# A change to a kernel

A Trainium2 kernel in raw Bass. Each change is traced through the code before it is run; then its result is given, and at the end why.

## The inputs

From the reference program:

~~~python
kernel_name = 'mk_adaln_d1_jaxref_r8_ef8d47'
~~~

The reference program's inputs, by name, type and shape:

~~~text
L0_attn_x: float32 [16, 256, 128]
L0_attn_inW_f: float32 [512, 128]
L0_attn_convW_f: float32 [256, 1, 4]
L0_attn_convB_f: float32 [256]
L0_attn_xpW_f: float32 [40, 256]
L0_attn_dtW_f: float32 [256, 8]
L0_attn_dtB_f: float32 [256]
L0_attn_Alog_f: float32 [256, 16]
L0_attn_Dp_f: float32 [256]
L0_attn_outW_f: float32 [128, 256]
L0_attn_inW_b: float32 [512, 128]
L0_attn_convW_b: float32 [256, 1, 4]
L0_attn_convB_b: float32 [256]
L0_attn_xpW_b: float32 [40, 256]
L0_attn_dtW_b: float32 [256, 8]
L0_attn_dtB_b: float32 [256]
L0_attn_Alog_b: float32 [256, 16]
L0_attn_Dp_b: float32 [256]
L0_attn_outW_b: float32 [128, 256]
L0_ffn_router_w: float32 [8, 128]
L0_ffn_w1: float32 [8, 128, 256]
L0_ffn_w2: float32 [8, 256, 128]
L0_c: float32 [16, 128]
L0_wmod: float32 [128, 768]
~~~

## The kernel

This version passes the check below. Parts that the changes do not touch are left out, as marked.

~~~python
import concourse.bass as bass
from concourse import mybir
from contextlib import ExitStack
F32 = mybir.dt.float32
BF16 = mybir.dt.bfloat16
U32 = mybir.dt.uint32
ALU = mybir.AluOpType
ACT = mybir.ActivationFunctionType
P = 128
BATCH, SEQ, DM = 16, 256, 128
DI, NS, DTR, TAPS = 256, 16, 8, 4
ND = DI // P
NE, FH = 8, 256
KF = FH // P
CB = 2
CT = CB * SEQ
NCH = BATCH // CB
TT = CT // P
W = ND * CT
PAD = SEQ + 1
WP = ND * CB * PAD
NSTEP = 2 * NS
RING = 4
HB = 4
LEAD = 3
DPARTS = 3
GB = 6
GS = 4
EPS = 1e-5
NORM = 2 * TT + 6
XR = 2 * NS + DTR
FIELDS = [("ident", P), ("iota8", NE),
          ("inw", 2 * 2 * DI), ("xpw", 2 * ND * XR), ("dtw", 2 * DI), ("convw", 2 * ND * TAPS), ("convb", 2 * ND),
          ("dtb", 2 * ND), ("alog", 2 * ND * NS), ("dp", 2 * ND), ("rw", NE),
          ("outw", 2 * ND * DM), ("w1", NE * FH), ("w2", NE * KF * DM)]
AT, NW = {}, 0
for _name, _n in FIELDS:
    AT[_name] = (NW, NW + _n)
    NW += _n
EARLY = AT["rw"][1]
BANK_USES = {
    "stage": ["xiB0", "out", "dtB0", "xiF0", "dtF0"],
    "stage2": ["xiB1", "attT", "dtB1", "xiF1", "dtF1"],
    "ps_h": ["zB0", "xdB", "ln2T", "ffn0", "ffn1", "ffn2", "ffn3", "ffn4", "ffn5", "zF0", "xdF", "ffn6", "ffn7"],
    "ps_h1": ["zB1", "ln1T", "ffn0", "ffn1", "ffn2", "ffn3", "ffn4", "ffn5", "zF1", "ffn6", "ffn7"]}
EVERY_USE = [use for uses in BANK_USES.values() for use in uses]
AFTER = ["out", "attT", "ln2T", "router"] + [f"ffn{e}" for e in range(NE)]
BEFORE_F = ["ln1T", "xiF0", "xiF1", "zF0", "zF1", "xdF", "dtF0", "dtF1"]
def build(nc, x_l, modpack, wpack, bc_rows, out_l):
    ctx = ExitStack()
    with ctx:
        def sb(name, shape, dt=F32):
            return ctx.enter_context(nc.sbuf_tensor(name, shape, dt))
        def pb(name, shape=(P, CT), dt=F32):
            return ctx.enter_context(nc.psum_tensor(name, list(shape), dt))
        def sem(name):
            return ctx.enter_context(nc.semaphore(name))
        wt = sb("wt", [P, NW])
        def field(name):
            return wt[:, AT[name][0]:AT[name][1]]
# ... lines 61 to 83 left out
        var = sb("var", [P, TT])
        newton = sb("newton", [P, TT])
        rstd = sb("rstd", [P, TT])
# ... lines 87 to 107 left out
        att = sb("att", [P, CT])
# ... lines 109 to 111 left out
        var2 = sb("var2", [P, TT])
        newton2 = sb("newton2", [P, TT])
        rstd2 = sb("rstd2", [P, TT])
        shift2 = sb("shift2", [P, TT])
        xn2 = sb("xn2", [P, TT, DM])
# ... lines 117 to 129 left out
        stage, stage2 = pb("stage"), pb("stage2")
        pair = [stage, stage2]
        ps_h = pb("ps_h")
        ps_h1 = pb("ps_h1")
        h_pair = [ps_h, ps_h1]
        ps_o = [pb("ps_o0"), pb("ps_o1")]
        def seqs(buf, r):
            return buf[:, r, :].rearrange("p (k b t) -> p k b t", k=ND, b=CB)[:, :, :, 0:SEQ]
# ... lines 138 to 143 left out
        ln1_s, xn_done, ln1_full, hT_done = sem("ln1_s"), sem("xn_done"), sem("ln1_full"), sem("hT_done")
# ... lines 145 to 156 left out
        ln2_s, xn2_done, ln2_full, h2T_done = sem("ln2_s"), sem("xn2_done"), sem("ln2_full"), sem("h2T_done")
# ... lines 158 to 164 left out
        seed1, seed2 = sem("seed1"), sem("seed2")
# ... lines 166 to 225 left out
            def iteration(i, first=False, after=True, before=True, ends=True):
                for s in range(NSTEP):
                    load_b(NSTEP * i + s, 2 * i + s // NS, s // NS, s % NS, s if first else RING,
                           last=(not before and s == NSTEP - 1))
                    load_c(NSTEP * i + s, s // NS, s % NS, s if first else RING)
                    if s == 0 and before:
                        sp.wait_ge(xn_done, TT * (i + 1))
                        load_x_in(i + 1)
                    elif s == 6 and ends:
                        store(i - 2)
                    elif s == 10:
                        store_rows(2 * i + 1, 1)
                    elif s == 7 and after:
                        load_x1(i - 1)
                    elif s == 24 and before:
                        store_rows(2 * i + 2, 0)
# ... lines 242 to 257 left out
        def _(pe):
# ... lines 259 to 268 left out
            def zz(q, d, k, c):
                pe.wait_ge(hT_done, CB * (c + 1))
                nc.tensor.matmul(h_pair[k][:], inw[:, d, DI + k * P:DI + (k + 1) * P], hT[:],
                                 start=True, stop=True).then_inc(z_full, 1)
# ... lines 273 to 277 left out
            def dt(q, d, k):
                pe.wait_ge(xdbl_done, q + 1)
                nc.tensor.matmul(pair[k][:], dtw[32:32 + DTR, d, k * P:(k + 1) * P], xdbl[32:32 + DTR, :],
                                 start=True, stop=True).then_inc(dt_full, 1)
            def nsum(t, q, n, first=False):
                pe.wait_ge(hc_done, t + 1)
                if n == 0 and not first:
                    pe.wait_ge(y_read, ND * q)
                for k in range(ND):
                    last = nc.tensor.matmul(ps_y[k][:], ident, hc[:, n % HB, k, :], start=(n == 0), stop=(n == NS - 1))
                last.then_inc(summed, 1)
# ... lines 289 to 297 left out
            def ln2T(c):
                pe.wait_ge(xn2_done, TT * (c + 1))
                transpose_tiles(ps_h, xn2[:].rearrange("p s d -> p (s d)")).then_inc(ln2_full, 1)
            def router(c):
                pe.wait_ge(h2T_done, CB * (c + 1))
                if not (isinstance(c, int) and c == 0):
                    pe.wait_ge(comb_s, NE * TT * c)
                for s in range(TT):
                    last = nc.tensor.matmul(ps_o[0][:, s * NE:(s + 1) * NE], h2T[:, s * P:(s + 1) * P], rw,
                                            start=True, stop=True)
                last.then_inc(router_full, 1)
            def hidden0(c, e):
                nc.tensor.matmul(ps_h[:], w1[:, e, 0:P], h2T[:], start=True, stop=True).then_inc(h_full, 1)
            def hidden1(c, e):
                nc.tensor.matmul(ps_h1[:], w1[:, e, P:2 * P], h2T[:], start=True, stop=True).then_inc(h_full, 1)
            def expert_out(c, e, first=False):
                pe.wait_ge(gelu_done, NE * c + e + 1)
                if e == 0:
                    pe.wait_ge(logits_done, c + 1)
                if not first:
                    pe.wait_ge(comb_s, NE * TT * c + TT * (e - 1))
                for s in range(TT):
                    for k in range(KF):
                        last = nc.tensor.matmul(ps_o[e % 2][:, s * DM:(s + 1) * DM], g[:, e % GB, k, s * P:(s + 1) * P],
                                                w2[:, e, k, :], start=(k == 0), stop=(k == KF - 1))
                last.then_inc(o_full, 1)
            def side(use, i, skip, before):
                c = i - 1
                if use.startswith("eo"):
                    e = int(use[2:])
                    expert_out(c, e, first=(e < 2 and isinstance(i, int) and i == 1))
                    return
                if use.startswith("xd"):
                    wait_bank(pe, "ps_h", use, i, skip, before)
                    xd(2 * i + (1 if use == "xdB" else 2), 1 if use == "xdB" else 0)
                    return
                if use.startswith("ffn"):
                    wait_bank(pe, "ps_h", use, i, skip, before)
                    hidden0(c, int(use[3:]))
                if use.startswith("ffn"):
                    wait_bank(pe, "ps_h1", use, i, skip, before)
                    hidden1(c, int(use[3:]))
                    return
                if use == "router":
                    router(c)
                    return
                wait_bank(pe, [bank for bank in BANK_USES if use in BANK_USES[bank]][0], use, i, skip, before)
                if use == "out":
                    outproj(c)
                elif use == "attT":
                    attT(c)
                elif use == "ln2T":
                    ln2T(c)
                elif use == "ln1T":
                    ln1T(i + 1)
                else:
                    back = "B" in use
                    d, q, cc = (1, 2 * i + 1, i) if back else (0, 2 * i + 2, i + 1)
                    k = int(use[-1])
                    if use.startswith("xi"):
                        xi(q, d, k, cc)
                    elif use.startswith("z"):
                        zz(q, d, k, cc)
                    else:
                        dt(q, d, k)
            PE_SIDE = {0: ["xiB0", "xiB1"], 1: ["zB0", "zB1"], 3: ["out"], 4: ["xdB"], 5: ["ln1T", "attT", "dtB0"],
                       6: ["dtB1"], 8: ["xiF0", "xiF1"], 9: ["ln2T"], 10: ["router", "ffn0"], 11: ["ffn1"], 12: ["ffn2"],
                       13: ["ffn3"], 14: ["ffn4"], 15: ["ffn5"], 16: ["zF0", "zF1"], 17: ["eo0"], 18: ["eo1"],
                       19: ["xdF"], 20: ["dtF0", "dtF1"], 21: ["eo2", "ffn6"], 22: ["eo3", "ffn7"],
                       26: ["eo4"], 27: ["eo5"], 28: ["eo6"], 29: ["eo7"]}
            def iteration(i, before, skip=(), first=False):
                q0 = 2 * i
                for s in range(NSTEP):
                    t = NSTEP * i + s
                    if s > 0:
                        nsum(t - 1, q0 + (s - 1) // NS, (s - 1) % NS, first=(first and s == 1))
                    elif not first:
                        nsum(t - 1, q0 - 1, NS - 1)
                    for use in PE_SIDE.get(s, []):
                        if use not in skip:
                            side(use, i, skip, before)
            pe.wait_ge(silu_c_done, 1)
            for j in range(6):
                last = nc.tensor.matmul(stage[:, j * BATCH:(j + 1) * BATCH],
                                        wmod[:, j * DM:(j + 1) * DM], silu_c[:], start=True, stop=True)
            last.then_inc(mod_full, 1)
            for r in range(BATCH // 4):
                if r:
                    pe.wait_ge(gb_s, r)
                for j in range(4):
                    b = 4 * r + j
                    last = nc.tensor.matmul(ps_h[:, j * DM:(j + 1) * DM], silu_c[:, b:b + 1].to_broadcast([P, P]),
                                            wmod[:, 5 * DM:6 * DM], start=True, stop=True)
                last.then_inc(gb_full, 1)
            pe.wait_ge(gb_s, BATCH // 4)
            pe.wait_ge(w_early, 16)
            pe.wait_ge(mods_s, 1)
            for use in BEFORE_F:
                side(use, -1, [x for x in EVERY_USE if x not in BEFORE_F],
                     {"stage": (mods_s, 1), "stage2": (mods_s, 1), "ps_h": (gb_s, BATCH // 4), "ps_h1": None})
            pe.wait_ge(w_late, 16)
            def last_uses(i, skip=()):
                kept = {bank: [x for x in uses if x not in skip] for bank, uses in BANK_USES.items()}
                return {bank: reader(bank, uses[-1], i) if uses else None for bank, uses in kept.items()}
            iteration(0, last_uses(-1, AFTER), skip=AFTER + [f"eo{e}" for e in range(NE)], first=True)
            iteration(1, last_uses(0, AFTER))
            with pe.Fori(2, NCH - 1) as i:
                iteration(i, last_uses(i - 1))
            iteration(NCH - 1, last_uses(NCH - 2), skip=BEFORE_F)
            nsum(NSTEP * NCH - 1, 2 * NCH - 1, NS - 1)
            for use in AFTER:
                if use == f"ffn{GS}":
                    for e in range(GS):
                        expert_out(NCH - 1, e)
                side(use, NCH, [x for x in EVERY_USE if x not in AFTER], last_uses(NCH - 1, BEFORE_F))
            for e in range(GS, NE):
                expert_out(NCH - 1, e)
        @block.scalar
        def _(act):
            def xn1(c):
                act.wait_ge(ln1_s, NORM * (c + 1))
                for s in range(TT):
                    nc.scalar.activation(xn[:, s, :], x_in[:, s, :], ACT.Identity, scale=rstd[:, s:s + 1],
                                         bias=shift[:, s:s + 1]).then_inc(xn_done, 1)
            def modulate1(c):
                act.wait_ge(ln1_full, c + 1)
                for b in range(CB):
                    nc.scalar.activation(hT[:, b * SEQ:(b + 1) * SEQ], ps_h1[:, b * SEQ:(b + 1) * SEQ], ACT.Identity,
                                         scale=mods[:, 1, bass.ds(CB * c + b, 1)],
                                         bias=mods[:, 0, bass.ds(CB * c + b, 1)]).then_inc(hT_done, 1)
            def centre(q, d, k):
                act.wait_ge(xi_full, ND * q + k + 1)
                if k == 0 and not (isinstance(q, int) and q == 0):
                    act.wait_ge(expln_s, 3 * q)
                    act.wait_ge(corr_done, q)
                nc.scalar.activation(xc[:, k, :], pair[k][:], ACT.Identity, scale=convw[:, d, k, TAPS - 1:TAPS],
                                     bias=convb[:, d, k:k + 1]).then_inc(centre_done, 1)
            def silus(q, d):
                for k in range(ND):
                    act.wait_ge(z_full, ND * q + k + 1)
                    if k == 0 and not (isinstance(q, int) and q < 2):
                        act.wait_ge(y2_done, q - 1)
                    nc.scalar.activation(sz[:, d, k, :], h_pair[k][:], ACT.Silu).then_inc(sz_done, 1)
                act.wait_ge(conv_s, ND * (TAPS - 1) * (q + 1))
                if not (isinstance(q, int) and q < 2):
                    act.wait_ge(y_read, ND * (q - 1))
                nc.scalar.activation(u[:, d], xc[:], ACT.Silu).then_inc(u_done, 1)
            def xdbl_copy(q, d):
                act.wait_ge(xd_full, q + 1)
                if not (isinstance(q, int) and q == 0):
                    act.wait_ge(rows_stored, 16 * q)
                nc.scalar.copy(xdbl[0:XR, :], ps_h[0:XR, :]).then_inc(xdbl_done, 1)
            def dt_acts(q, d, k, first=False):
                act.wait_ge(dt_full, ND * q + k + 1)
                if k == 0 and not first:
                    act.wait_ge(delta_s, DPARTS * (q - 1) + 2)
                nc.scalar.activation(sp_e[:, k, :], pair[k][:], ACT.Abs, bias=dtb[:, d, k:k + 1]).then_inc(dt_act, 1)
                nc.scalar.activation(sp_r[:, k, :], pair[k][:], ACT.Relu, bias=dtb[:, d, k:k + 1]).then_inc(dt_act, 1)
            def exp_ln(q):
                act.wait_ge(dt_act, 2 * ND * (q + 1))
                nc.scalar.activation(sp_e[:], sp_e[:], ACT.Exp, scale=-1.0).then_inc(expln_s, 1)
                act.wait_ge(expln_s, 3 * q + 1)
                nc.scalar.activation(xc[:], sp_e[:], ACT.Identity, bias=1.0).then_inc(expln_s, 1)
                act.wait_ge(expln_s, 3 * q + 2)
                nc.scalar.activation(sp_l[:], xc[:], ACT.Ln).then_inc(expln_s, 1)
            def step(t, q, d, n, head):
                r = n % RING
                if n == 0:
                    act.wait_ge(delta_s, DPARTS * q + 2)
                if head >= RING:
                    act.wait_ge(scan_done, t - RING + 1)
                else:
                    act.wait_ge(zeroed, 1)
                for k in range(ND):
                    nc.scalar.activation(seqs(decay, r)[:, k], delta[:, d, k, :].rearrange("p (b t) -> p b t", b=CB),
                                         ACT.Exp, scale=amat[:, d, k, n:n + 1]).then_inc(decay_done, 1)
            def att_scale(c):
                act.wait_ge(out_full, c + 1)
                for b in range(CB):
                    nc.scalar.activation(att[:, b * SEQ:(b + 1) * SEQ], stage[:, b * SEQ:(b + 1) * SEQ], ACT.Identity,
                                         scale=mods[:, 2, bass.ds(CB * c + b, 1)]).then_inc(att_done, 1)
            def xn2_(c):
                act.wait_ge(ln2_s, NORM * (c + 1))
                for s in range(TT):
                    nc.scalar.activation(xn2[:, s, :], x1[:, s, :], ACT.Identity, scale=rstd2[:, s:s + 1],
                                         bias=shift2[:, s:s + 1]).then_inc(xn2_done, 1)
            def modulate2(c):
                act.wait_ge(ln2_full, c + 1)
                for b in range(CB):
                    nc.scalar.activation(h2T[:, b * SEQ:(b + 1) * SEQ], ps_h[:, b * SEQ:(b + 1) * SEQ], ACT.Identity,
                                         scale=mods[:, 4, bass.ds(CB * c + b, 1)],
                                         bias=mods[:, 3, bass.ds(CB * c + b, 1)]).then_inc(h2T_done, 1)
            def gate_exp(c):
                act.wait_ge(gap_done, c + 1)
                nc.scalar.activation(gap_e[:], gap[:], ACT.Exp).then_inc(gap_exp, 1)
            def hidden_copy(c, e, head=False):
                for k in range(KF):
                    act.wait_ge(h_full, 2 * NE * c + 2 * e + k + 1)
                    if k == 0 and not (head and e < GB):
                        act.wait_ge(o_full, NE * c + max(0, e - GB + 1))
                    nc.scalar.copy(g[:, e % GB, k, :], (ps_h if k == 0 else ps_h1)[:]).then_inc(hidden_copied, 1)
            def gelus(c, e0):
                act.wait_ge(hidden_copied, 2 * NE * c + 2 * (e0 + GS))
                for e in range(e0, e0 + GS):
                    nc.scalar.activation(g[:, e % GB], g[:, e % GB], ACT.Gelu).then_inc(gelu_done, 1)
            def side(s, i, after=True, before=True, first=False, second=False):
                c = i - 1
                qb, qf = 2 * i + 1, 2 * i + 2
                if s == 1:
                    centre(qb, 1, 0)
                    centre(qb, 1, 1)
                elif s == 4:
                    silus(qb, 1)
                elif s == 5:
                    if after:
                        att_scale(c)
                    xdbl_copy(qb, 1)
                    if before:
                        xn1(i + 1)
                elif s == 6:
                    dt_acts(qb, 1, 0)
                    if before:
                        modulate1(i + 1)
                elif s == 7:
                    dt_acts(qb, 1, 1)
                    exp_ln(qb)
                elif s == 9 and after:
                    xn2_(c)
                elif s == 10:
                    if before:
                        centre(qf, 0, 0)
                        centre(qf, 0, 1)
                    if after:
                        modulate2(c)
                elif s in (11, 12, 13, 14, 15, 16) and after:
                    hidden_copy(c, s - 11, second)
                    if s == 14:
                        gate_exp(c)
                    elif s == 16:
                        gelus(c, 0)
                elif s == 18 and before:
                    silus(qf, 0)
                elif s == 20 and before:
                    xdbl_copy(qf, 0)
                elif s == 21 and before:
                    dt_acts(qf, 0, 0)
                    dt_acts(qf, 0, 1)
                elif s == 22 and before:
                    exp_ln(qf)
                elif s in (23, 24) and after:
                    hidden_copy(c, s - 17)
                elif s == 25 and after:
                    gelus(c, GS)
            def iteration(i, first=False, **kw):
                for s in range(NSTEP):
                    step(NSTEP * i + s, 2 * i + s // NS, s // NS, s % NS, s if first else RING)
                    side(s - LEAD, i, first=first, **kw)
            act.wait_ge(modpack_loaded, 16)
            nc.scalar.activation(silu_c[:], ct, ACT.Silu).then_inc(silu_c_done, 1)
            act.wait_ge(w_early, 16)
            act.wait_ge(mod_full, 1)
            nc.scalar.copy(mods[:].rearrange("p j b -> p (j b)"), stage[:, 0:6 * BATCH]).then_inc(mods_s, 1)
            for r in range(BATCH // 4):
                act.wait_ge(gb_full, r + 1)
                nc.scalar.copy(gb_rows[:, 4 * r:4 * r + 4, :].rearrange("p b d -> p (b d)"), ps_h[:]).then_inc(gb_s, 1)
            xn1(0)
            act.wait_ge(mods_s, 6)
# ... lines 565 to 570 left out
            dt_acts(0, 0, 0, True)
            dt_acts(0, 0, 1)
            exp_ln(0)
            act.wait_ge(a_neg, 1)
            iteration(0, first=True, after=False)
            iteration(1, second=True)
            with act.Fori(2, NCH - 1) as i:
                iteration(i)
            iteration(NCH - 1, before=False)
            c = NCH - 1
            att_scale(c)
            xn2_(c)
            modulate2(c)
            gate_exp(c)
            for e0 in range(0, NE, GS):
                for e in range(e0, e0 + GS):
                    hidden_copy(c, e)
                gelus(c, e0)
        @block.vector
        def _(dve):
            def norm_stats(src, st, m, v, s_, hold, c):
                for s in range(TT):
                    nc.vector.bn_stats(st[:, s, :], src[:, s, :]).then_inc(s_, 1)
                dve.wait_ge(s_, NORM * c + TT)
                nc.vector.memset(held[0:1, hold:hold + 1], 0.0)
                for s in range(TT):
                    nc.vector.bn_aggr(m[:, s, :], st[:, s, :]).then_inc(s_, 1)
                dve.wait_ge(s_, NORM * c + 2 * TT)
                nc.vector.tensor_scalar(v[:], m[:, :, 1], EPS, None, ALU.add).then_inc(s_, 1)
            def norm_root(m, v, rs, tmp, sh, s_, seed_done, c):
                n0 = NORM * c + 2 * TT + 1
# ... lines 602 to 610 left out
                nc.vector.scalar_tensor_tensor(out=sh[:], in0=m[:, :, 0], scalar=-1.0, in1=rs[:], op0=ALU.mult,
                                               op1=ALU.mult).then_inc(s_, 1)
            def ln1(c, first=False):
                dve.wait_ge(x_in_loaded, 16 * (c + 1))
                if not first:
                    dve.wait_ge(xn_done, TT * c)
                norm_stats(x_in, stats, mv, var, ln1_s, 0, c)
            def ln1_root(c):
                norm_root(mv, var, rstd, newton, shift, ln1_s, seed1, c)
            def taps(q, d, k):
                v = xc[:, k, :].rearrange("p (b t) -> p b t", b=CB)
                x = pair[k][:].rearrange("p (b t) -> p b t", b=CB)
                for j in range(TAPS - 1):
                    if j == 0:
                        dve.wait_ge(centre_done, ND * q + k + 1)
                    else:
                        dve.wait_ge(conv_s, (TAPS - 1) * (ND * q + k) + j)
                    shift_by = TAPS - 1 - j
                    there, here = slice(0, SEQ - shift_by), slice(shift_by, SEQ)
                    if d:
                        there, here = here, there
                    nc.vector.scalar_tensor_tensor(out=v[:, :, here], in0=x[:, :, there],
                                                   scalar=convw[:, d, k, j:j + 1], in1=v[:, :, here], op0=ALU.mult,
                                                   op1=ALU.add).then_inc(conv_s, 1)
            def correction(q):
                dve.wait_ge(expln_s, 3 * q + 2)
                nc.vector.scalar_tensor_tensor(out=sp_e[:], in0=xc[:], scalar=-1.0, in1=sp_e[:], op0=ALU.add,
                                               op1=ALU.subtract).then_inc(corr_done, 1)
# ... lines 639 to 647 left out
            def times_c(t, q, n, head):
                dve.wait_ge(scan_done, t + 1)
                dve.wait_ge(c_loaded[n % RING], 16 * (NS // RING * q + n // RING + 1))
                if head >= HB:
                    dve.wait_ge(summed, t - HB + 1)
                nc.vector.tensor_tensor(hc[:, n % HB].rearrange("p k (b t) -> p k b t", b=CB), seqs(state, n % 2),
                                        c_sb[:, n % RING, :].rearrange("p (b t) -> p b t", b=CB).unsqueeze(1)
                                        .to_broadcast([P, ND, CB, SEQ]), ALU.mult).then_inc(hc_done, 1)
            def residual(c):
                dve.wait_ge(attT_full, c + 1)
                dve.wait_ge(x1_loaded, 16 * (c + 1))
                nc.vector.tensor_tensor(x1[:].rearrange("p s d -> p (s d)"), stage2[:],
                                        x1[:].rearrange("p s d -> p (s d)"), ALU.add).then_inc(x1_done, 1)
            def ln2(c):
                dve.wait_ge(x1_done, c + 1)
                norm_stats(x1, stats2, mv2, var2, ln2_s, 1, c)
            def ln2_root(c):
                norm_root(mv2, var2, rstd2, newton2, shift2, ln2_s, seed2, c)
            def route_a(c):
                dve.wait_ge(router_full, c + 1)
                nc.vector.tensor_copy(logits[:].rearrange("p s e -> p (s e)"), ps_o[0][:, 0:TT * NE]).then_inc(logits_done, 1)
                dve.wait_ge(logits_done, c + 1)
                nc.vector.memset(held[0:1, 2:3], 0.0)
                n0 = 2 * TT + 7
                for s in range(TT):
                    nc.vector.max(top[:, s, :], logits[:, s, :]).then_inc(route_s, 1)
                dve.wait_ge(route_s, n0 * c + TT)
                nc.vector.memset(held[0:1, 3:4], 0.0)
                for s in range(TT):
                    nc.vector.max_index(top_i[:, s, :], top[:, s, :], logits[:, s, :]).then_inc(route_s, 1)
                nc.vector.tensor_tensor(gap[:], top[:, :, 1:2], top[:, :, 0:1], ALU.subtract).then_inc(gap_done, 1)
                dve.wait_ge(route_s, n0 * c + 2 * TT)
                nc.vector.tensor_copy(top_f[:], top_i[:, :, 0:2]).then_inc(route_s, 1)
            def route_b(c):
                n0 = 2 * TT + 7
                k0 = n0 * c + 2 * TT + 1
                dve.wait_ge(gap_exp, c + 1)
                nc.vector.tensor_scalar(gate[:, :, 0:1], gap_e[:], 1.0, None, ALU.add).then_inc(route_s, 1)
                dve.wait_ge(route_s, k0 + 1)
                nc.vector.reciprocal(gate[:, :, 1:2], gate[:, :, 0:1]).then_inc(route_s, 1)
                dve.wait_ge(route_s, k0 + 2)
                nc.vector.tensor_tensor(gate[:, :, 2:3], gate[:, :, 1:2], gap_e[:], ALU.mult).then_inc(route_s, 1)
                for j in range(2):
                    nc.vector.tensor_tensor(pick[:, j], iota8.unsqueeze(1).to_broadcast([P, TT, NE]),
                                            top_f[:, :, j:j + 1].to_broadcast([P, TT, NE]), ALU.is_equal).then_inc(route_s, 1)
                dve.wait_ge(route_s, k0 + 5)
                nc.vector.tensor_tensor(pick[:].rearrange("p j s e -> p s j e"), pick[:].rearrange("p j s e -> p s j e"),
                                        gate[:, :, 1:3].unsqueeze(3).to_broadcast([P, TT, 2, NE]),
                                        ALU.mult).then_inc(route_s, 1)
                dve.wait_ge(route_s, k0 + 6)
                nc.vector.tensor_tensor(wexp[:], pick[:, 0], pick[:, 1], ALU.add).then_inc(wexp_done, 1)
            def combine(c, e):
                dve.wait_ge(o_full, NE * c + e + 1)
                if e == 0:
                    dve.wait_ge(wexp_done, c + 1)
                    if not (isinstance(c, int) and c == 0):
                        dve.wait_ge(stored, 16 * c)
                else:
                    dve.wait_ge(comb_s, NE * TT * c + TT * e)
                for s in range(TT):
                    src = ps_o[e % 2][:, s * DM:(s + 1) * DM]
                    if e == 0:
                        nc.vector.tensor_scalar(acc[:, s, :], src, wexp[:, s, 0:1], None, ALU.mult).then_inc(comb_s, 1)
                    else:
                        nc.vector.scalar_tensor_tensor(out=acc[:, s, :], in0=src, scalar=wexp[:, s, e:e + 1],
                                                       in1=acc[:, s, :], op0=ALU.mult, op1=ALU.add).then_inc(comb_s, 1)
            def side(s, i, after=True, before=True, first=False):
                c = i - 1
                qb, qf = 2 * i + 1, 2 * i + 2
                if s == 0 and before:
                    ln1(i + 1)
                elif s == 1 and after:
                    y_out_b(c)
                elif s == 2:
                    taps(qb, 1, 0)
                elif s == 3:
                    taps(qb, 1, 1)
                elif s == 4 and before:
                    ln1_root(i + 1)
                elif s == 7 and after:
                    residual(c)
                    ln2(c)
                elif s == 9:
                    correction(qb)
                    if after:
                        ln2_root(c)
                elif s == 11 and before:
                    taps(qf, 0, 0)
                elif s == 12 and before:
                    taps(qf, 0, 1)
                elif s == 13 and after:
                    route_a(c)
                elif s == 15 and after:
                    route_b(c)
                elif s == 17:
                    y_out_f(i)
                elif s == 24 and before:
                    correction(qf)
                e = {19: 0, 20: 1, 22: 2, 23: 3, 28: 4, 29: 5, 30: 6, 31: 7}.get(s)
                if e is not None and after:
                    combine(c, e)
            def y_out_b(c):
                y_pass(2 * c + 1, 1, c)
            def y_out_f(c):
                y_pass(2 * c, 0, c)
            def y_pass(q, d, c):
                dve.wait_ge(summed, NS * (q + 1))
                if not (isinstance(c, int) and c == 0):
                    dve.wait_ge(out_full, c)
                for k in range(ND):
                    nc.vector.scalar_tensor_tensor(out=y2[:, d, k, :], in0=u[:, d, k, :], scalar=dp[:, d, k:k + 1],
                                                   in1=ps_y[k][:], op0=ALU.mult, op1=ALU.add).then_inc(y_read, 1)
            def iteration(i, first=False, **kw):
                for s in range(NSTEP):
                    t = NSTEP * i + s
                    scan(t, 2 * i + s // NS, s // NS, s % NS, s if first else RING)
                    if not (first and s == 0):
                        times_c(t - 1, 2 * i + (s - 1) // NS, (s - 1) % NS, s - 1 if first else RING)
                    side(s, i, first=first, **kw)
# ... lines 767 to 770 left out
            dve.wait_ge(mods_s, 1)
            nc.vector.tensor_scalar(mods[:, 1], mods[:, 1], 1.0, None, ALU.add).then_inc(mods_s, 1)
            nc.vector.tensor_scalar(mods[:, 4], mods[:, 4], 1.0, None, ALU.add).then_inc(mods_s, 1)
            nc.vector.scalar_tensor_tensor(out=mod_t[:, 0], in0=mods[:, 2], scalar=-1.0, in1=mods[:, 2], op0=ALU.mult,
                                           op1=ALU.max).then_inc(mods_s, 1)
# ... lines 776 to 784 left out
            nc.vector.tensor_scalar(amat[:].rearrange("p r k n -> p (r k n)"),
                                    amat[:].rearrange("p r k n -> p (r k n)"), -1.0, None, ALU.mult).then_inc(a_neg, 1)
            dve.wait_ge(gb_s, BATCH // 4)
            hv = hc[:, 0:2].rearrange("p a k t -> p (a k t)")
# ... lines 789 to 794 left out
            dve.wait_ge(gb_fix, 3)
            nc.vector.tensor_tensor(gv, gv, hv, ALU.mult).then_inc(gb_fix, 1)
            dve.wait_ge(gb_fix, 4)
            iteration(0, first=True, after=False)
            iteration(1)
            with dve.Fori(2, NCH - 1) as i:
                iteration(i)
            iteration(NCH - 1, before=False)
            times_c(NSTEP * NCH - 1, 2 * NCH - 1, NS - 1, RING)
            c = NCH - 1
            y_out_b(c)
            residual(c)
            ln2(c)
            ln2_root(c)
            route_a(c)
            route_b(c)
            for e in range(NE):
                combine(c, e)
        @block.gpsimd
        def _(pool):
            def root_seed(v, rs, s_, seed_done, used, c):
                pool.wait_ge(s_, NORM * c + 2 * TT + 1)
                if not (isinstance(c, int) and c == 0):
                    pool.wait_ge(used, TT * c)
                nc.gpsimd.tensor_tensor(rs[:], v[:], minus_half[:], ALU.pow).then_inc(seed_done, 1)
            def delta_part(q, d, part):
                if part == 0:
                    pool.wait_ge(expln_s, 3 * (q + 1))
                    pool.wait_ge(corr_done, q + 1)
                    nc.gpsimd.tensor_tensor(sp_l[:], sp_l[:], sp_e[:], ALU.subtract).then_inc(delta_s, 1)
                elif part == 1:
                    pool.wait_ge(delta_s, DPARTS * q + 1)
                    nc.gpsimd.tensor_tensor(delta[:, d], sp_l[:], sp_r[:], ALU.add).then_inc(delta_s, 1)
                else:
                    pool.wait_ge(delta_s, DPARTS * q + 2)
                    nc.gpsimd.tensor_tensor(du[:, d], delta[:, d], u[:, d], ALU.mult).then_inc(delta_s, 1)
            def drive_step(t, q, d, n, head):
                r = n % RING
                pool.wait_ge(b_loaded[r], 16 * (NS // RING * q + n // RING + 1))
                if n == 0:
                    pool.wait_ge(delta_s, DPARTS * (q + 1))
                if head >= RING:
                    pool.wait_ge(scan_done, t - RING + 1)
                else:
                    pool.wait_ge(zeroed, 1)
                nc.gpsimd.tensor_tensor(seqs(drive, r), du[:, d].rearrange("p k (b t) -> p k b t", b=CB),
                                        b_sb[:, r, :].rearrange("p (b t) -> p b t", b=CB).unsqueeze(1)
                                        .to_broadcast([P, ND, CB, SEQ]), ALU.mult).then_inc(drive_done, 1)
            def gate_y(q, d):
                pool.wait_ge(y_read, ND * (q + 1))
                nc.gpsimd.tensor_tensor(y2[:, d], y2[:, d], sz[:, d], ALU.mult).then_inc(y2_done, 1)
            def finish(c):
                pool.wait_ge(comb_s, NE * TT * (c + 1))
                rows = acc[:].rearrange("p (b s) d -> p b s d", b=CB)
                nc.gpsimd.tensor_tensor(rows, rows, gb_rows[:, bass.ds(CB * c, CB), :].unsqueeze(2)
                                        .to_broadcast([P, CB, TT // CB, DM]), ALU.mult).then_inc(out_s, 1)
                pool.wait_ge(out_s, 2 * c + 1)
                nc.gpsimd.tensor_tensor(acc[:], acc[:], x1[:], ALU.add).then_inc(out_s, 1)
            def iteration(i, first=False, after=True, before=True, ends=True):
                for s in range(NSTEP):
                    drive_step(NSTEP * i + s, 2 * i + s // NS, s // NS, s % NS, s if first else RING)
                    if s == 3 and ends:
                        finish(i - 2)
                    if s == 5 and after:
                        gate_y(2 * i - 1, 1)
                    elif s == 4 and before:
                        root_seed(var, rstd, ln1_s, seed1, xn_done, i + 1)
                    elif s == 10 and after:
                        root_seed(var2, rstd2, ln2_s, seed2, xn2_done, i - 1)
                    elif s in (12, 14, 15):
                        delta_part(2 * i + 1, 1, (12, 14, 15).index(s))
                    elif s == 20:
                        gate_y(2 * i, 0)
                    elif s in (28, 29, 30) and before:
                        delta_part(2 * i + 2, 0, s - 28)
            nc.gpsimd.memset(minus_half[:], -0.5).then_inc(half_set, 1)
            pool.wait_ge(half_set, 1)
            root_seed(var, rstd, ln1_s, seed1, xn_done, 0)
            for part in range(DPARTS):
                delta_part(0, 0, part)
            iteration(0, first=True, after=False, ends=False)
            iteration(1, ends=False)
            pool.wait_ge(gb_fix, 4)
            with pool.Fori(2, NCH - 1) as i:
# ... lines 879 to 884 left out
def kernel(**inputs):
# ... lines 886 to 893 left out
    def both(name):
        return [a[f"L0_attn_{name}_f"], a[f"L0_attn_{name}_b"]]
    def channels(v):
        return v.reshape(ND, P, -1).transpose(1, 0, 2)
    put("ident", np.eye(P, dtype=np.float32))
    put("iota8", np.tile(np.arange(NE, dtype=np.float32), (P, 1)))
# ... lines 900 to 922 left out
    args = [nc.dram_tensor(k, v.shape, mybir.dt.from_np(v.dtype), kind="ExternalInput").ap() for k, v in arrays.items()]
    args.append(nc.dram_tensor("bc_rows", (2, 2 * NS, CT), F32, kind="Internal").ap())
    args.append(nc.dram_tensor("out_l", x_l.shape, F32, kind="ExternalOutput").ap())
# ... lines 926 to 929 left out
~~~

## The check

Each version is built for the chip and then run in the instruction-level simulator with its race detector on. The run must end, and the outputs must be finite and agree with the reference within bounds. A version can fail by a data race, a semaphore race, a deadlock, NaN or inf, wrong values, a read of memory that it has not written, or a refusal by the build. The simulator fills memory that was never written with NaN and refuses most reads of bytes that still belong to an earlier tile.

## Change 1, to the kernel above

~~~diff
--- before.py
+++ after.py
@@ -38,14 +38,31 @@
     AT[_name] = (NW, NW + _n)
     NW += _n
 EARLY = AT["rw"][1]
-BANK_USES = {
-    "stage": ["xiB0", "out", "dtB0", "xiF0", "dtF0"],
-    "stage2": ["xiB1", "attT", "dtB1", "xiF1", "dtF1"],
-    "ps_h": ["zB0", "xdB", "ln2T", "ffn0", "ffn1", "ffn2", "ffn3", "ffn4", "ffn5", "zF0", "xdF", "ffn6", "ffn7"],
-    "ps_h1": ["zB1", "ln1T", "ffn0", "ffn1", "ffn2", "ffn3", "ffn4", "ffn5", "zF1", "ffn6", "ffn7"]}
+PE_SIDE = {0: "xiB0 xiB1", 1: "zB0 zB1", 3: "out", 4: "xdB", 5: "ln1T attT dtB0", 6: "dtB1", 8: "xiF0 xiF1", 9: "ln2T",
+           10: "router ffn0", 11: "ffn1", 12: "ffn2", 13: "ffn3", 14: "ffn4", 15: "ffn5", 16: "zF0 zF1", 17: "eo0",
+           18: "eo1", 19: "xdF eo2", 20: "dtF0 dtF1", 21: "eo3 ffn6", 22: "ffn7", 26: "eo4", 27: "eo5", 28: "eo6",
+           29: "eo7"}
+ACT_SIDE = {1: "centreB0 centreB1", 4: "siluB", 5: "att xdB xn1", 6: "dtB0 mod1", 7: "dtB1 explnB", 9: "centreF0 centreF1 xn2",
+            10: "mod2", 11: "hid0", 12: "hid1", 13: "hid2", 14: "hid3 gapexp", 15: "hid4", 16: "hid5 gelu0",
+            18: "siluF", 20: "xdF", 21: "dtF0 dtF1", 22: "explnF", 23: "hid6", 24: "hid7", 25: "gelu1"}
+DVE_SIDE = {0: "ln1", 1: "yB", 2: "tapsB0", 3: "tapsB1", 4: "root1", 7: "res", 9: "corrB root2", 12: "tapsF0",
+            13: "tapsF1", 14: "routeA", 15: "routeB", 17: "yF", 19: "comb0", 20: "comb1", 22: "comb2", 23: "comb3",
+            24: "corrF", 28: "comb4", 29: "comb5", 30: "comb6", 31: "comb7"}
+POOL_SIDE = {3: "finish", 5: "gateB", 4: "seed1", 10: "seed2", 12: "dB0", 14: "dB1", 15: "dB2", 20: "gateF", 28: "dF0",
+             29: "dF1", 30: "dF2"}
+AFTER = ("out attT ln2T router ffn0 ffn1 ffn2 ffn3 ffn4 ffn5 ffn6 ffn7 eo0 eo1 eo2 eo3 eo4 eo5 eo6 eo7 att xn2 mod2 hid0 "
+         "hid1 hid2 hid3 hid4 hid5 hid6 hid7 gapexp gelu0 gelu1 yB res root2 routeA routeB comb0 comb1 comb2 comb3 comb4 "
+         "comb5 comb6 comb7 gateB seed2").split()
+NEXT = ("ln1T xiF0 xiF1 zF0 zF1 xdF dtF0 dtF1 xn1 mod1 centreF0 centreF1 siluF explnF ln1 root1 tapsF0 tapsF1 corrF seed1 "
+        "dF0 dF1 dF2").split()
+FFN = [f"ffn{e}" for e in range(NE)]
+BANK_OF = {"stage": ["xiB0", "out", "dtB0", "xiF0", "dtF0"],
+           "stage2": ["xiB1", "attT", "dtB1", "xiF1", "dtF1"],
+           "ps_h": ["zB0", "xdB", "ln2T", "zF0", "xdF"] + FFN,
+           "ps_h1": ["zB1", "ln1T", "zF1"] + FFN}
+PE_ORDER = [use for step in sorted(PE_SIDE) for use in PE_SIDE[step].split()]
+BANK_USES = {bank: [use for use in PE_ORDER if use in uses] for bank, uses in BANK_OF.items()}
 EVERY_USE = [use for uses in BANK_USES.values() for use in uses]
-AFTER = ["out", "attT", "ln2T", "router"] + [f"ffn{e}" for e in range(NE)]
-BEFORE_F = ["ln1T", "xiF0", "xiF1", "zF0", "zF1", "xdF", "dtF0", "dtF1"]
 def build(nc, x_l, modpack, wpack, bc_rows, out_l):
     ctx = ExitStack()
     with ctx:
@@ -360,11 +377,6 @@
                         zz(q, d, k, cc)
                     else:
                         dt(q, d, k)
-            PE_SIDE = {0: ["xiB0", "xiB1"], 1: ["zB0", "zB1"], 3: ["out"], 4: ["xdB"], 5: ["ln1T", "attT", "dtB0"],
-                       6: ["dtB1"], 8: ["xiF0", "xiF1"], 9: ["ln2T"], 10: ["router", "ffn0"], 11: ["ffn1"], 12: ["ffn2"],
-                       13: ["ffn3"], 14: ["ffn4"], 15: ["ffn5"], 16: ["zF0", "zF1"], 17: ["eo0"], 18: ["eo1"],
-                       19: ["xdF"], 20: ["dtF0", "dtF1"], 21: ["eo2", "ffn6"], 22: ["eo3", "ffn7"],
-                       26: ["eo4"], 27: ["eo5"], 28: ["eo6"], 29: ["eo7"]}
             def iteration(i, before, skip=(), first=False):
                 q0 = 2 * i
                 for s in range(NSTEP):
@@ -373,7 +385,7 @@
                         nsum(t - 1, q0 + (s - 1) // NS, (s - 1) % NS, first=(first and s == 1))
                     elif not first:
                         nsum(t - 1, q0 - 1, NS - 1)
-                    for use in PE_SIDE.get(s, []):
+                    for use in PE_SIDE.get(s, "").split():
                         if use not in skip:
                             side(use, i, skip, before)
             pe.wait_ge(silu_c_done, 1)
@@ -392,26 +404,21 @@
             pe.wait_ge(gb_s, BATCH // 4)
             pe.wait_ge(w_early, 16)
             pe.wait_ge(mods_s, 1)
-            for use in BEFORE_F:
-                side(use, -1, [x for x in EVERY_USE if x not in BEFORE_F],
+            for use in [x for x in PE_ORDER if x in NEXT]:
+                side(use, -1, [x for x in EVERY_USE if x not in NEXT],
                      {"stage": (mods_s, 1), "stage2": (mods_s, 1), "ps_h": (gb_s, BATCH // 4), "ps_h1": None})
             pe.wait_ge(w_late, 16)
             def last_uses(i, skip=()):
                 kept = {bank: [x for x in uses if x not in skip] for bank, uses in BANK_USES.items()}
                 return {bank: reader(bank, uses[-1], i) if uses else None for bank, uses in kept.items()}
-            iteration(0, last_uses(-1, AFTER), skip=AFTER + [f"eo{e}" for e in range(NE)], first=True)
+            iteration(0, last_uses(-1, AFTER), skip=AFTER, first=True)
             iteration(1, last_uses(0, AFTER))
             with pe.Fori(2, NCH - 1) as i:
                 iteration(i, last_uses(i - 1))
-            iteration(NCH - 1, last_uses(NCH - 2), skip=BEFORE_F)
+            iteration(NCH - 1, last_uses(NCH - 2), skip=NEXT)
             nsum(NSTEP * NCH - 1, 2 * NCH - 1, NS - 1)
-            for use in AFTER:
-                if use == f"ffn{GS}":
-                    for e in range(GS):
-                        expert_out(NCH - 1, e)
-                side(use, NCH, [x for x in EVERY_USE if x not in AFTER], last_uses(NCH - 1, BEFORE_F))
-            for e in range(GS, NE):
-                expert_out(NCH - 1, e)
+            for use in [x for x in PE_ORDER if x in AFTER]:
+                side(use, NCH, [x for x in EVERY_USE if x not in AFTER], last_uses(NCH - 1, NEXT))
         @block.scalar
         def _(act):
             def xn1(c):
@@ -500,54 +507,38 @@
                 act.wait_ge(hidden_copied, 2 * NE * c + 2 * (e0 + GS))
                 for e in range(e0, e0 + GS):
                     nc.scalar.activation(g[:, e % GB], g[:, e % GB], ACT.Gelu).then_inc(gelu_done, 1)
-            def side(s, i, after=True, before=True, first=False, second=False):
+            def side(s, i, after=True, before=True, first=False, second=False, last=False):
                 c = i - 1
-                qb, qf = 2 * i + 1, 2 * i + 2
-                if s == 1:
-                    centre(qb, 1, 0)
-                    centre(qb, 1, 1)
-                elif s == 4:
-                    silus(qb, 1)
-                elif s == 5:
-                    if after:
+                for piece in ACT_SIDE.get(s, "").split():
+                    if (piece in AFTER and not after) or (piece in NEXT and not before) or (last and piece not in AFTER):
+                        continue
+                    q, d, cc = (2 * i + 1, 1, i) if "B" in piece else (2 * i + 2, 0, i + 1)
+                    if piece.startswith("centre"):
+                        centre(q, d, int(piece[-1]))
+                    elif piece.startswith("silu"):
+                        silus(q, d)
+                    elif piece.startswith("xd"):
+                        xdbl_copy(q, d)
+                    elif piece.startswith("dt"):
+                        dt_acts(q, d, int(piece[-1]))
+                    elif piece.startswith("expln"):
+                        exp_ln(q)
+                    elif piece == "xn1":
+                        xn1(i + 1)
+                    elif piece == "mod1":
+                        modulate1(i + 1)
+                    elif piece == "att":
                         att_scale(c)
-                    xdbl_copy(qb, 1)
-                    if before:
-                        xn1(i + 1)
-                elif s == 6:
-                    dt_acts(qb, 1, 0)
-                    if before:
-                        modulate1(i + 1)
-                elif s == 7:
-                    dt_acts(qb, 1, 1)
-                    exp_ln(qb)
-                elif s == 9 and after:
-                    xn2_(c)
-                elif s == 10:
-                    if before:
-                        centre(qf, 0, 0)
-                        centre(qf, 0, 1)
-                    if after:
+                    elif piece == "xn2":
+                        xn2_(c)
+                    elif piece == "mod2":
                         modulate2(c)
-                elif s in (11, 12, 13, 14, 15, 16) and after:
-                    hidden_copy(c, s - 11, second)
-                    if s == 14:
+                    elif piece == "gapexp":
                         gate_exp(c)
-                    elif s == 16:
-                        gelus(c, 0)
-                elif s == 18 and before:
-                    silus(qf, 0)
-                elif s == 20 and before:
-                    xdbl_copy(qf, 0)
-                elif s == 21 and before:
-                    dt_acts(qf, 0, 0)
-                    dt_acts(qf, 0, 1)
-                elif s == 22 and before:
-                    exp_ln(qf)
-                elif s in (23, 24) and after:
-                    hidden_copy(c, s - 17)
-                elif s == 25 and after:
-                    gelus(c, GS)
+                    elif piece.startswith("hid"):
+                        hidden_copy(c, int(piece[3:]), second)
+                    else:
+                        gelus(c, GS * int(piece[4:]))
             def iteration(i, first=False, **kw):
                 for s in range(NSTEP):
                     step(NSTEP * i + s, 2 * i + s // NS, s // NS, s % NS, s if first else RING)
@@ -577,15 +568,8 @@
             with act.Fori(2, NCH - 1) as i:
                 iteration(i)
             iteration(NCH - 1, before=False)
-            c = NCH - 1
-            att_scale(c)
-            xn2_(c)
-            modulate2(c)
-            gate_exp(c)
-            for e0 in range(0, NE, GS):
-                for e in range(e0, e0 + GS):
-                    hidden_copy(c, e)
-                gelus(c, e0)
+            for s in range(NSTEP):
+                side(s, NCH, before=False, last=True)
         @block.vector
         def _(dve):
             def norm_stats(src, st, m, v, s_, hold, c):
@@ -711,41 +695,35 @@
                     else:
                         nc.vector.scalar_tensor_tensor(out=acc[:, s, :], in0=src, scalar=wexp[:, s, e:e + 1],
                                                        in1=acc[:, s, :], op0=ALU.mult, op1=ALU.add).then_inc(comb_s, 1)
-            def side(s, i, after=True, before=True, first=False):
+            def side(s, i, after=True, before=True, first=False, last=False):
                 c = i - 1
-                qb, qf = 2 * i + 1, 2 * i + 2
-                if s == 0 and before:
-                    ln1(i + 1)
-                elif s == 1 and after:
-                    y_out_b(c)
-                elif s == 2:
-                    taps(qb, 1, 0)
-                elif s == 3:
-                    taps(qb, 1, 1)
-                elif s == 4 and before:
-                    ln1_root(i + 1)
-                elif s == 7 and after:
-                    residual(c)
-                    ln2(c)
-                elif s == 9:
-                    correction(qb)
-                    if after:
+                for piece in DVE_SIDE.get(s, "").split():
+                    if (piece in AFTER and not after) or (piece in NEXT and not before) or (last and piece not in AFTER):
+                        continue
+                    q, d = (2 * i + 1, 1) if "B" in piece else (2 * i + 2, 0)
+                    if piece == "ln1":
+                        ln1(i + 1)
+                    elif piece == "root1":
+                        ln1_root(i + 1)
+                    elif piece.startswith("taps"):
+                        taps(q, d, int(piece[-1]))
+                    elif piece.startswith("corr"):
+                        correction(q)
+                    elif piece == "yB":
+                        y_out_b(c)
+                    elif piece == "yF":
+                        y_out_f(i)
+                    elif piece == "res":
+                        residual(c)
+                        ln2(c)
+                    elif piece == "root2":
                         ln2_root(c)
-                elif s == 11 and before:
-                    taps(qf, 0, 0)
-                elif s == 12 and before:
-                    taps(qf, 0, 1)
-                elif s == 13 and after:
-                    route_a(c)
-                elif s == 15 and after:
-                    route_b(c)
-                elif s == 17:
-                    y_out_f(i)
-                elif s == 24 and before:
-                    correction(qf)
-                e = {19: 0, 20: 1, 22: 2, 23: 3, 28: 4, 29: 5, 30: 6, 31: 7}.get(s)
-                if e is not None and after:
-                    combine(c, e)
+                    elif piece == "routeA":
+                        route_a(c)
+                    elif piece == "routeB":
+                        route_b(c)
+                    else:
+                        combine(c, int(piece[4:]))
             def y_out_b(c):
                 y_pass(2 * c + 1, 1, c)
             def y_out_f(c):
@@ -801,15 +779,8 @@
                 iteration(i)
             iteration(NCH - 1, before=False)
             times_c(NSTEP * NCH - 1, 2 * NCH - 1, NS - 1, RING)
-            c = NCH - 1
-            y_out_b(c)
-            residual(c)
-            ln2(c)
-            ln2_root(c)
-            route_a(c)
-            route_b(c)
-            for e in range(NE):
-                combine(c, e)
+            for s in range(NSTEP):
+                side(s, NCH, before=False, last=True)
         @block.gpsimd
         def _(pool):
             def root_seed(v, rs, s_, seed_done, used, c):
@@ -853,20 +824,24 @@
             def iteration(i, first=False, after=True, before=True, ends=True):
                 for s in range(NSTEP):
                     drive_step(NSTEP * i + s, 2 * i + s // NS, s // NS, s % NS, s if first else RING)
-                    if s == 3 and ends:
-                        finish(i - 2)
-                    if s == 5 and after:
-                        gate_y(2 * i - 1, 1)
-                    elif s == 4 and before:
-                        root_seed(var, rstd, ln1_s, seed1, xn_done, i + 1)
-                    elif s == 10 and after:
-                        root_seed(var2, rstd2, ln2_s, seed2, xn2_done, i - 1)
-                    elif s in (12, 14, 15):
-                        delta_part(2 * i + 1, 1, (12, 14, 15).index(s))
-                    elif s == 20:
-                        gate_y(2 * i, 0)
-                    elif s in (28, 29, 30) and before:
-                        delta_part(2 * i + 2, 0, s - 28)
+                    for piece in POOL_SIDE.get(s, "").split():
+                        if (piece in AFTER and not after) or (piece in NEXT and not before):
+                            continue
+                        if piece == "finish":
+                            if ends:
+                                finish(i - 2)
+                        elif piece == "gateB":
+                            gate_y(2 * i - 1, 1)
+                        elif piece == "gateF":
+                            gate_y(2 * i, 0)
+                        elif piece == "seed1":
+                            root_seed(var, rstd, ln1_s, seed1, xn_done, i + 1)
+                        elif piece == "seed2":
+                            root_seed(var2, rstd2, ln2_s, seed2, xn2_done, i - 1)
+                        elif piece.startswith("dB"):
+                            delta_part(2 * i + 1, 1, int(piece[2:]))
+                        else:
+                            delta_part(2 * i + 2, 0, int(piece[2:]))
             nc.gpsimd.memset(minus_half[:], -0.5).then_inc(half_set, 1)
             pool.wait_ge(half_set, 1)
             root_seed(var, rstd, ln1_s, seed1, xn_done, 0)
~~~

### Trace

1. The diff, in order.
 - Tables: `PE_SIDE` moves to module level as strings, with eo2 at 19, eo3 at 21 and ffn7 alone at 22. `ACT_SIDE`, `DVE_SIDE`, `POOL_SIDE` are new. `AFTER`, `NEXT` and `BANK_USES` are rebuilt.
 - PE: prologue and tail iterate `PE_ORDER`; explicit `expert_out` loops vanish.
 - ACT: `side` is driven by the table, centreF moves 10 to 9, and the tail becomes `side(s, NCH, before=False, last=True)`.
 - DVE: tapsF 11, 12 become 12, 13; routeA 13 becomes 14; same tail form.
 - Pool: same steps, table form.

2. `BANK_USES` values. PE_ORDER is xiB0 xiB1 zB0 zB1 out xdB ln1T attT dtB0 dtB1 xiF0 xiF1 ln2T router ffn0..ffn5 zF0 zF1 eo0 eo1 xdF eo2 dtF0 dtF1 eo3 ffn6 ffn7 eo4..eo7. Filtering gives stage: xiB0 out dtB0 xiF0 dtF0; stage2: xiB1 attT dtB1 xiF1 dtF1; ps_h: zB0 xdB ln2T ffn0..5 zF0 xdF ffn6 ffn7; ps_h1: zB1 ln1T ffn0..5 zF1 ffn6 ffn7. All four equal the old lists, so `wait_bank` gets the same data.

3. Name filters. Old PE AFTER lacked eo names; iteration 0 added them, and the new AFTER holds them. `last_uses(-1, AFTER)` filters bank names only, so extra names do nothing. NEXT contains the old eight PE names; added ones are not in PE_ORDER. Does a string collide across engines? PE "xdF" is in NEXT and so is ACT "xdF"; "dtF0" likewise; AFTER has "xn2", "att", "hid", "gelu". Old ACT gates: silus F before, xdbl F before, dt F before, expln F before: all in NEXT. "comb", "yB", "res", "root2", "routeA", "routeB" are in AFTER, "yF" in neither, as before. Pool "dF0" in NEXT, "seed2" and "gateB" in AFTER. No gate differs.

4. Dispatch by letters. ACT "xdB" and "xdF" reach `startswith("xd")`; "xn1" and "xn2" do not. "explnB" contains B. "siluB" gives q=2i+1. centreB0: int of last character 0. "dtB0" starts with dt. "gelu0" has index 4: `gelus(c, GS*0)`; "gelu1" gives GS. "hid6"[3:] is 6. DVE: "corrB" and "comb0" differ at the second letter onward; `piece[4:]` of comb3 is 3. "root1", "root2", "routeA" compare by equality. Pool "dB0"[2:] is 0, with seed names caught earlier. Every piece lands on its function.

5. PE eo2 at step 19, eo3 at 21. `expert_out(c,2)` waits gelu_done ≥ 8c+3 and comb_s ≥ 32c+4 (NE*TT=32, TT=4, e-1=1), that is, combine 0 complete. Combine 0 sits at DVE side 19, after scan and times_c at 19. Gelus 0..3 come at ACT side 16, loop step 19. PE step 19 first does nsum(t-1), then xdF, then eo2. DVE step 19: scan 19, times_c(18), combine 0, needing o_full of eo0 (PE 17). times_c(18) needs summed of nsum 14. No cycle. DVE combine 1 at 20 waits eo1 at PE 18.
 eo3 at 21 needs comb_s ≥ 32c+8, combine 1 at DVE 20; DVE reaches 20 with times_c(19), needing summed 16 from PE step 17. ACT side 20/21 copies xdF, dtF; xdF precedes eo2. PE at 21 before ffn6: ffn6 was formerly after eo2, now after eo3. hid6 at side 23 needs o_full ≥ 8c+1. Fine.

6. Does PE waiting at 21 for combine 1 hold anything that DVE 20 needs? dtF at PE 20 precedes it. Scan 20 needs decay (ACT loop step 20) and drive; ACT loop step 20 runs side 17, empty, after side 16 at loop 19, whose hid5 needs ffn5 (PE 15). ACT has no dependence on PE 21. That closes.

7. Does eo2 write ps_o[0] before combine 0 has read it? The comb_s wait of 32c+4 covers that. eo3 writes ps_o[1] after 32c+8. Covered.

8. ACT centreF at side 9, loop step 12. `centre(qf,0,0)` waits xi_full ≥ 2q+1 (PE 8), expln_s ≥ 3q (exp_ln(qb) at side 7, q=qf=qb+1) and corr_done ≥ q, that is correction(qb), at DVE side 9. It now precedes xn2_. Order in "centreF0 centreF1 xn2": ACT waits for DVE correction(qb) at DVE step 9. DVE step 9 up to corrB: scan(9), times_c(8), corrB. So no cycle there. Before corrB on DVE is residual at 7, needing attT; attT on PE 5 needs att_done from ACT side 5 (loop 8). Earlier than loop 12. ln2 needs x1_loaded and only earlier things.
 xc overwritten by centreF: its readers are exp_ln's Ln (expln_s 3q) and correction (corr_done q). Both waited. The sp_e write is unrelated.

9. Can xn2 after centre make a cycle? root2 at DVE 9 needs the Pool seed2 at Pool 10, which needs drive_step(10) waiting scan_done ≥ t-3, that is scan 6. DVE ln2_root waits on seed2. DVE at 9, ahead of scan 10. Fine; unchanged. corrB comes before root2 on DVE, and centreF waits only on corrB.

10. DVE tapsF at 12 and 13, with convolution finish for silus F at ACT side 18 (loop 21), needing conv_s ≥ 6(q+1). Fine. The next writer of the banks: dtF at PE 20 waits for taps via `wait_bank` (unseen), with the taps earlier in DVE. Does any earlier consumer need tapsF? stage after xiF0 is next used by dtF0. No. scan_done pacing: PE step 20's dtF needs taps at DVE 13, satisfied.

11. DVE routeA at 14: reads ps_o[0] after router_full, increments logits_done, waited by eo0 at PE 17. DVE 14 precedes. gap_done feeds gapexp at ACT side 14 (loop 17). ACT loop 17 blocks until DVE 14 finishes; DVE 14 needs scan(14), decay of ACT loop 14. Route_b at DVE 15 needs gap_exp, so DVE stops at 15 until ACT completes loop step 17 side 14. Before gapexp come step 15, 16, 17 and hid0..hid3. step(17) waits scan_done ≥ t-3, meaning scans through 13 of it: 14 counts. step 17 also has n=1. step(16), n=0, waits delta_s ≥ 3q+2 for q=qb: Pool pieces dB0 and dB1 at 12 and 14. Pool 14's drive_step needs scan 10. dB0 needs corrB. Fine. hid3 needs ffn3 at PE 13, where PE's nsum(12) needs times_c(12), DVE 13. ps_h wait for ffn3 is on hid2. PE router at 10 waits h2T_done (ACT side 10, loop 13) and comb_s. Fine. DVE 15 did scan(15), times_c(14) before route_b; decay 15 is ACT loop 15. No cycle, the same wait existed already.

12. silus u write: dB2 reading u at Pool 15 and yF at 17 keep their relation.

13. Head flags. `hidden_copy(c, int, second)` now passes second for hid6 and hid7 too. With `head and e < GB`, GB=6: e=6,7 fail e<6, so the wait stays. In the tail, second=False; the old tail also passed False. For iteration 1, gelus unaffected. `last=True` drops xdB and the like; AFTER pieces remain.
 `dt_acts` default first False as before.

14. Tail orders. PE tail: out attT ln2T router ffn0..5 eo0 eo1 eo2 eo3 ffn6 ffn7 eo4..7. The old tail put eo0..3 before ffn4. Will gelus agree? ACT tail: att, xn2, mod2, hid0..hid2, hid3 gapexp, hid4, hid5 gelu0, hid6, hid7, gelu1. hid5 waits h_full of ffn5, issued before eo0: good. For e=4,5 the o_full wait is 8c+max(0,e-5)=8c: satisfied by the previous chunk. `gelus(c,0)` waits hidden_copied ≥ 16c+8, met. hid6 needs o_full ≥ 8c+1, eo0 issued first; hid7 8c+2. eo0 needs gelu_done. eo2 needs combine 0, eo3 combine 1.

15. DVE tail: yB, res, root2, routeA, routeB, comb0..7. routeB needs gap_exp; ACT has done hid0..3 before it; PE ffn0..3 need no DVE work beyond router_full, whose inputs precede. comb order increases. ACT's h banks: ffn5 waits for hid4. Slots g: eight experts in six slots, e=6 overwrites slot 0 after eo0. Is gelu0's slot intact? Slots 0..3 gelu'd, 4 and 5 wait for gelu1. OK. `y_out_b(c)` in side uses c=i-1=NCH-1=7: right.
 Pool tail is hidden but unchanged.

16. `side(use, NCH, ...)` for eo: `first=(e<2 and i==1)` is False with NCH=8, giving comb_s ≥ 32c+4(e-1). For e=0: 32c-4, satisfied. Waits on unseen `reader` take the same uses and i. In old iterations the eo set was handled identically. If `reader` names hard thresholds by use, moved tapsF keep counts, since taps order is unchanged in conv_s.

17. Semaphore check of moved centreF against xn2: they increment centre_done and xn2_done separately. sp and ps banks: does centreF at ACT 9 read stage while DVE reads it? tapsF wait centre_done. PSUM collision ACT/DVE on stage: centre(0) reads stage while DVE taps wait on it; residual reading stage2 at DVE 7 precedes xiF1 by `wait_bank`. Closed. The `PE_SIDE` name is used only by PE; no local shadow of `NEXT`.

18. Forecast: the riskiest change is eo2 at 19 writing ps_o[0], closed by `pe.wait_ge(comb_s, NE * TT * c + TT * (e - 1))`; next is centreF overwriting xc, closed by its expln_s and corr_done waits. No fault was found; remaining doubt lies in the unprinted `reader` and `wait_bank`. A pass is expected.

Verdict before the run: it passes the check (chance of passing: 90 in 100).

### Result

The version passed the check.

## Why change 1 passed

A near version read memory that it had not written, or went out of bounds:

~~~text
RuntimeError: Attempt to read data for sbuf tensor g (id: 58) accessed memory that's uninitialized
~~~

From that version to this one:

~~~diff
--- before.py
+++ after.py
@@ -43,5 +43,5 @@
            18: "eo1", 19: "xdF eo2", 20: "dtF0 dtF1", 21: "eo3 ffn6", 22: "ffn7", 26: "eo4", 27: "eo5", 28: "eo6",
            29: "eo7"}
-ACT_SIDE = {1: "centreB0 centreB1", 4: "siluB", 5: "att xdB xn1", 6: "dtB0 mod1", 7: "dtB1 explnB", 9: "centreF0 cenF1 xn2",
+ACT_SIDE = {1: "centreB0 centreB1", 4: "siluB", 5: "att xdB xn1", 6: "dtB0 mod1", 7: "dtB1 explnB", 9: "centreF0 centreF1 xn2",
             10: "mod2", 11: "hid0", 12: "hid1", 13: "hid2", 14: "hid3 gapexp", 15: "hid4", 16: "hid5 gelu0",
             18: "siluF", 20: "xdF", 21: "dtF0 dtF1", 22: "explnF", 23: "hid6", 24: "hid7", 25: "gelu1"}
~~~

The refactor replaces explicit branches with names, and the easiest break is a name that no branch or filter recognises. In ACT `side`, unmatched pieces end in `else: gelus(c, GS * int(piece[4:]))`, and skipping depends on membership in `AFTER` or `NEXT`. In the passing table, `centreF1` matches `piece.startswith("centre")` and stands in `NEXT`; `gelu0` and `gelu1` are the only pieces that reach the `else`.

The near version spells the piece `cenF1`. It is in neither list, so iteration 0 does not skip it, and it fails the `centre` test. The slice `piece[4:]` is "1", so with c = -1 the call is `gelus(-1, 4)`. Its wait is 2*8*(-1) + 2*(4+4) = 0 and blocks nothing. The loop takes e = 4 to 7, slots 4, 5, 0, 1 of `g`. Every `hid` piece is in `AFTER` and skipped there, so `g` was never written. The message names `g`; slot 4 as first read is likely.

The deciding rule is the code's dispatch and membership test, with the check's ban on unwritten reads. The moved schedule is held by `pe.wait_ge(comb_s, NE * TT * c + TT * (e - 1))` for eo2 and eo3, and by the expln_s and corr_done waits in `centre`. Chip behaviour: not run.

The trace in hindsight. The forecast was right. Step 4 decided it, with step 3: dispatch and gating both by name.
Step 4, "differ at the second letter onward": "corrB" and "comb0" differ from the third letter.
Step 5, "needing summed 16 from PE step 17": summed 16 comes from nsum(15), issued at PE step 16.
Step 6, "ACT has no dependence on PE 21": `hid6` at ACT side 23 waits for ffn6, issued at PE step 21. The work up to ACT loop step 20 does not.
Steps 2, 10, 11, 15, 16 and 17 lean on left-out `wait_bank` or `reader`; the pass settles those doubts for the simulator only.

To carry over. When branches become a table of piece names, run every name through the skip lists and the prefix tests, and check which names fall to the final `else`, including in the first iteration with c = -1.
